# Graph attention and neighbour-sum layers over 6250 nodes and 100000 edges

A Trainium2 kernel in raw Bass, and a series of changes to it. Each change is traced through the code, then its result is given.

The kernel holds 6250 nodes as 49 tiles of 128 and cuts 100000 edges into 782 runs of 128, which `prepare_stage` lays out as 832 steps, each pairing a run with a tile. It fetches the index and weight rows of those steps with 39 indirect DMAs and turns them on the tensor engine. `dense_stage` multiplies node features by weights in seven batches of seven tiles. In the edge stages the gpsimd queue gathers node rows, the vector engine builds one-hot matrices, the tensor engine multiplies into rotating PSUM banks, and the vector engine folds each result into the row of `m.acc` or `m.top` that the step's tile selects. Counting semaphores order the engines; each `Signal` keeps a `base` that `past` moves on at the end of a stage.

## The inputs

The reference program's inputs, by name, type and shape:

~~~text
x: float32 [6250, 128]
src: int32 [100000]
dst: int32 [100000]
edge_weight: float32 [100000]
L0_gnn_W: float32 [128, 128]
L0_gnn_att_src: float32 [8, 16]
L0_gnn_att_dst: float32 [8, 16]
L0_gnn_bias: float32 [128]
L1_gnn_w0a: float32 [128, 256]
L1_gnn_b0a: float32 [256]
L1_gnn_w0b: float32 [256, 256]
L1_gnn_b0b: float32 [256]
L1_gnn_w1a: float32 [256, 256]
L1_gnn_b1a: float32 [256]
L1_gnn_w1b: float32 [256, 256]
L1_gnn_b1b: float32 [256]
L1_gnn_w2a: float32 [256, 128]
L1_gnn_b2a: float32 [128]
L1_gnn_w2b: float32 [128, 128]
L1_gnn_b2b: float32 [128]
L2_gnn_W: float32 [128, 128]
L2_gnn_att_src: float32 [4, 32]
L2_gnn_att_dst: float32 [4, 32]
L2_gnn_gat_bias: float32 [128]
L2_gnn_skip_W: float32 [128, 128]
L2_gnn_skip_b: float32 [128]
L2_gnn_ln_g: float32 [128]
L2_gnn_ln_b: float32 [128]
L3_gnn_W1: float32 [128, 128]
L3_gnn_b1: float32 [128]
L3_gnn_W2: float32 [128, 128]
L3_gnn_b2: float32 [128]
L3_gnn_W3: float32 [128, 128]
L3_gnn_b3: float32 [128]
~~~

## The kernel

This version passes the check below. Parts that the changes do not touch are left out, as marked.

~~~python
from contextlib import ExitStack
import concourse.bass as bass
from concourse import mybir
fp32 = mybir.dt.float32
i32 = mybir.dt.int32
ALU = mybir.AluOpType
ACT = mybir.ActivationFunctionType
AX = mybir.AxisListType
DVE_ONLY = [mybir.EngineType.DVE]
P = 128
N = 6250
D = 128
E = 100000
TILES = -(-N // P)
NPAD = TILES * P
RUNS = -(-E // P)
EPAD = RUNS * P
U = 16
GROUP = 64
GROUPS = -(-(RUNS + TILES - 1) // GROUP)
STEPS = GROUPS * GROUP
TURNS = STEPS // U
BATCH = 7
BATCHES = TILES // BATCH
HID = 256
ACCW = HID + 1
BIG = 1e30
LN_EPS = 1e-5
SOFTMAX_EPS = 1e-16
SLOPE = 0.2
SELU_SCALE = 1.0507009873554805
SELU_ALPHA = 1.6732632423543772
COUNT_ROWS = 125
COUNT_COLS = E // COUNT_ROWS
assert TILES % BATCH == 0 and COUNT_ROWS * COUNT_COLS == E and STEPS % U == 0
class Signal:
    def __init__(self, nc, name):
        self.sem = nc.alloc_semaphore(name)
        self.base = 0
    def at(self, n):
        return self.base + n
    def past(self, n):
        self.base += n
class Memory:
    def __init__(self, nc, ctx):
        def sb(name, shape, dt=fp32):
            return ctx.enter_context(nc.sbuf_tensor(name, shape, dt))
        self.nc = nc
        self.rows = {w: nc.dram_tensor(f"rows_{w}", (NPAD, w), fp32, kind="Internal").ap()
                     for w in (4, 8, 128, 132, 136, 256)}
        self.run_dst = nc.dram_tensor("run_dst", (RUNS, P), i32, kind="Internal").ap()
        self.run_src = nc.dram_tensor("run_src", (RUNS, P), i32, kind="Internal").ap()
        self.run_weight = nc.dram_tensor("run_weight", (RUNS, P), fp32, kind="Internal").ap()
        self.tile_list = nc.dram_tensor("tile_list", (1, STEPS), i32, kind="Internal").ap()
# ... lines 55 to 75 left out
        self.onehot = sb("onehot", [P, 8, P])
        self.turned = sb("turned", [P, 4, P])
        self.here = sb("here", [P, 4, 16])
        self.logit = sb("logit", [P, 4, 8])
        self.logit2 = sb("logit2", [P, 4, 8])
        self.message = sb("message", [P, 4, 136])
        self.stage = sb("stage", [P, BATCH, HID])
        self.stageT = sb("stageT", [P, 2, BATCH * P])
        self.psum = ctx.enter_context(nc.psum_tensor("psum", [P, 8, 512], fp32))
        for name in ("chain", "achain", "loaded", "stored", "copied", "turned_up", "multiplied", "evacuated",
                     "act_turn", "dve_turn", "picked", "onehot_ready", "summed", "added", "degree_put",
                     "here_ready", "turned_ready", "turned_copied", "expanded", "logits_ready",
                     "probs_ready", "message_ready", "heads_turned", "scanned", "turned_back",
                     "maxima_copied", "present_ready", "const_ready", "indices_ready", "gate"):
            self.__dict__["s_" + name] = Signal(nc, "s_" + name)
        self.s_rows = [Signal(nc, f"s_rows_{u}") for u in range(U)]
class Chain:
    def __init__(self, engine, signal, turn=None, per_turn=0):
        self.engine, self.signal, self.turn, self.per_turn, self.n = engine, signal, turn, per_turn, 0
    def link(self, instruction):
        self.n += 1
        instruction.then_inc(self.signal.sem, 1)
        before = self.signal.at(self.n)
        if self.turn is not None:
            before = self.turn * self.per_turn + before
        self.engine.wait_ge(self.signal.sem, before)
def gate(m, engine):
    engine.sem_inc(m.s_gate.sem, 1)
def spread(vector, *shape):
    return vector.partition_broadcast(P)
def over_tiles(ap, width):
    return ap.unsqueeze(2).broadcast_to([P, TILES, width])
def over_nodes(row, width, tiles=TILES):
    return row.unsqueeze(1).broadcast_to([P, tiles, width])
def by_head(ap, heads):
    return ap.rearrange("p t (h c) -> p t h c", h=heads)
def load_stage(m, w, params, x):
    nc = m.nc
    count_dst = m.gathered[0:COUNT_ROWS, 0:4, 0:HID].rearrange("p a b -> p (a b)")[:, 0:COUNT_COLS].bitcast(i32)
    pad = EPAD - E
    with nc.Block() as block:
        @block.sync
        def _(sp):
            n = 0
            full = (TILES - 1) * P
            sp.wait_ge(m.s_const_ready.sem, m.s_const_ready.at(2))
            sp.dma_start(m.x[:, 0:TILES - 1, :], x[0:full, :].rearrange("(t p) d -> p t d", p=P)).then_inc(m.s_loaded.sem, 16)
            sp.dma_start(m.x[0:N - full, TILES - 1, :], x[full:N, :]).then_inc(m.s_loaded.sem, 16)
            sp.dma_start(count_dst, w["dst"].rearrange("(p c) -> p c", c=COUNT_COLS)).then_inc(m.s_loaded.sem, 16)
            n += 3
            whole = RUNS - 1
            for runs, name in ((m.run_dst, "dst"), (m.run_src, "src"), (m.run_weight, "edge_weight")):
                sp.dma_start(runs[0:whole, :], w[name][0:whole * P].rearrange("(r e) -> r e", e=P)).then_inc(m.s_loaded.sem, 16)
                sp.dma_start(runs[whole:RUNS, 0:P - pad], w[name][whole * P:E].rearrange("(r e) -> r e", r=1)).then_inc(m.s_loaded.sem, 16)
                n += 2
            for runs, row in ((m.run_dst, 0), (m.run_src, 1), (m.run_weight, 1)):
                source = m.pick_pad[0:1, row, 0:pad]
                if runs is m.run_weight:
                    source = source.bitcast(fp32)
                sp.dma_start(runs[whole:RUNS, P - pad:P], source).then_inc(m.s_loaded.sem, 16)
                n += 1
            for tile, source in params:
                sp.dma_start(tile, source).then_inc(m.s_loaded.sem, 16)
                n += 1
            sp.wait_ge(m.s_loaded.sem, m.s_loaded.at(16 * n))
            m.s_loaded.past(16 * n)
        @block.vector
        def _(dve):
            nc.vector.memset(m.pick_pad[0:1, 0, :], -1)
            nc.vector.memset(m.pick_pad[0:1, 1, :], 0).then_inc(m.s_const_ready.sem, 1)
            nc.vector.memset(m.ones[:, :], 1.0)
            nc.vector.memset(m.x[:, TILES - 1, :], 0.0).then_inc(m.s_const_ready.sem, 1)
        @block.gpsimd
        def _(pool):
            nc.gpsimd.memset(m.identity[:, :], 0.0).then_inc(m.s_copied.sem, 1)
            pool.wait_ge(m.s_copied.sem, m.s_copied.at(1))
            nc.gpsimd.affine_select(out=m.identity[:, :], in_=m.identity[:, :], compare_op=ALU.not_equal, fill=1.0,
                                    base=0, pattern=[[-1, P]], channel_multiplier=1)
            nc.gpsimd.iota(m.columns_i[:, :], pattern=[[1, P]], base=0, channel_multiplier=0)
            nc.gpsimd.iota(m.step_number_i[:, :], pattern=[[GROUP, GROUPS]], base=0, channel_multiplier=1)
    m.s_const_ready.past(2)
    m.s_copied.past(1)
    return count_dst
def prepare_stage(m, count_dst):
# ... lines 160 to 180 left out
    GT = [GROUP, GROUPS, TILES]
    GP = [GROUP, GROUPS, P]
    with nc.Block() as block:
        @block.vector
        def _(dve):
# ... lines 186 to 192 left out
            with dve.Fori(0, T1) as t:
                count = Chain(dve, m.s_dve_turn, t, 1)
                count.link(nc.vector.tensor_scalar(junk, dstf, bounds[0:COUNT_ROWS, bass.ds(t, 1)], 0.0, ALU.is_lt, ALU.add,
                                                   accum_out=below[0:COUNT_ROWS, bass.ds(t, 1)]))
            nc.vector.tensor_copy(number, m.columns[:, 0:TILES]).then_inc(m.s_copied.sem, 1)
            dve.wait_ge(m.s_multiplied.sem, m.s_multiplied.at(1))
            c.link(nc.vector.tensor_copy(start, m.psum[:, 0, 0:T1]))
            c.link(nc.vector.tensor_copy(start_i, start))
# ... lines 201 to 217 left out
            c.link(nc.vector.tensor_tensor(match, number[0:GROUP, :].unsqueeze(1).broadcast_to(GT),
                                           tile.unsqueeze(2).broadcast_to(GT), ALU.is_equal))
            c.link(nc.vector.tensor_tensor(match, match, lead[0:GROUP, :].unsqueeze(1).broadcast_to(GT), ALU.mult))
            c.link(nc.vector.tensor_reduce(run, match, AX.X, ALU.add))
            c.link(nc.vector.tensor_tensor(run, run, step[0:GROUP, :], ALU.add))
            c.link(nc.vector.tensor_scalar(run, run, float(RUNS - 1), None, ALU.min))
            c.link(nc.vector.tensor_copy(run_i, run))
            c.link(nc.vector.tensor_copy(tile_i, tile))
            nc.vector.tensor_scalar(tile128, tile, float(P), None, ALU.mult).then_inc(m.s_indices_ready.sem, 1)
            for u in range(3):
                dve.wait_ge(m.s_rows[u].sem, m.s_rows[u].at(16 * GROUPS))
            c.link(nc.vector.tensor_copy(row_f[:, 0], row_i["dst"]))
            c.link(nc.vector.tensor_copy(row_f[:, 1], row_i["src"]))
            c.link(nc.vector.tensor_copy(row_f[:, 2], row_i["weight"].bitcast(fp32)))
            c.link(nc.vector.memset(m.reset[:, :, 0:1], 0.0))
            c.link(nc.vector.tensor_tensor(m.reset[:, :, 1:P], row_f[:, 0, :, 1:P], row_f[:, 0, :, 0:P - 1], ALU.is_equal))
            c.link(nc.vector.memset(row_f[:, 3], 1.0))
            c.link(nc.vector.tensor_scalar(row_f[:, 3, :, 0:P - 1], m.reset[:, :, 1:P], -1.0, 1.0, ALU.mult, ALU.add))
            c.link(nc.vector.tensor_scalar(m.reset[:, :, :], m.reset[:, :, :], -1.0, BIG, ALU.add, ALU.mult))
            c.link(nc.vector.tensor_tensor(row_f[:, 0], row_f[:, 0], tile128.unsqueeze(2).broadcast_to(GP), ALU.subtract))
            c.link(nc.vector.tensor_scalar(row_f[:, 4], row_f[:, 0], float(2 * NPAD), None, ALU.add))
            c.link(nc.vector.tensor_tensor(row_f[:, 3], row_f[:, 3], row_f[:, 4], ALU.mult))
            nc.vector.tensor_scalar(row_f[:, 3], row_f[:, 3], float(-2 * NPAD), None, ALU.add).then_inc(m.s_copied.sem, 1)
            for a, target in enumerate((m.local, m.src, m.weight, m.last)):
                dve.wait_ge(m.s_turned_up.sem, m.s_turned_up.at(a + 1))
                flat = m.psum[:, 2 * a:2 * a + 2, :].rearrange("p a b -> p (a b)")[:, 0:STEPS]
                nc.vector.tensor_copy(target[:, :], flat).then_inc(m.s_evacuated.sem, 1)
            nc.vector.memset(m.acc[:, :, :], 0.0)
            m.s_chain.past(c.n)
        @block.tensor
        def _(pe):
            pe.wait_ge(m.s_copied.sem, m.s_copied.at(1))
            nc.tensor.matmul(m.psum[:, 0, 0:T1], m.ones[:, :], below[:, :], start=True, stop=True).then_inc(m.s_multiplied.sem, 1)
            pe.wait_ge(m.s_copied.sem, m.s_copied.at(2))
            for a in range(4):
                flat = m.psum[:, 2 * a:2 * a + 2, :].rearrange("p a b -> p (a b)")
                for g in range(GROUPS):
                    turned = nc.tensor.transpose(flat[:, g * GROUP:(g + 1) * GROUP], row_f[:, a, g, :], m.identity[0:GROUP, 0:GROUP])
                turned.then_inc(m.s_turned_up.sem, 1)
        @block.gpsimd
        def _(pool):
            pool.wait_ge(m.s_indices_ready.sem, m.s_indices_ready.at(1))
            for g in range(GROUPS):
                for u, (name, runs) in enumerate((("dst", m.run_dst), ("src", m.run_src), ("weight", m.run_weight_i))):
                    nc.gpsimd.indirect_dma_start(
                        row_i[name][:, g, :], None, runs, bass.IndirectOffsetOnAxis(ap=run_i[:, g:g + 1], axis=0)
                    ).then_inc(m.s_rows[u].sem, 16)
        @block.sync
        def _(sp):
            sp.wait_ge(m.s_indices_ready.sem, m.s_indices_ready.at(1))
            with nc.allow_non_contiguous_dma("a small table"):
                sp.dma_start(m.tile_list.rearrange("o (g p) -> (o p) g", p=GROUP), tile_i,
                             allow_slow_non_contiguous=True).then_inc(m.s_stored.sem, 16)
            sp.wait_ge(m.s_stored.sem, m.s_stored.at(16))
            sp.dma_start(m.tile_of[:, :], m.tile_list).then_inc(m.s_loaded.sem, 16)
            sp.wait_ge(m.s_loaded.sem, m.s_loaded.at(16))
    m.s_dve_turn.past(T1)
    m.s_copied.past(2)
    m.s_multiplied.past(1)
    m.s_indices_ready.past(1)
    for u in range(3):
        m.s_rows[u].past(16 * GROUPS)
    m.s_turned_up.past(4)
    m.s_evacuated.past(4)
    m.s_stored.past(16)
    m.s_loaded.past(16)
def dense_stage(m, source, blocks, weight, width, target, bias=None, relu=False):
    nc = m.nc
    turned = m.psum[:, 0:4, :].rearrange("p b c -> p (b c)")
    product = m.psum[:, 4:8, :].rearrange("p b c -> p (b c)")
    with nc.Block() as block:
        @block.vector
        def _(dve):
            with dve.Fori(0, BATCHES) as b:
                if True:
                    dve.wait_ge(m.s_turned_up.sem, b + m.s_turned_up.at(0))
                    nc.vector.tensor_scalar(m.stage[:, :, 0:blocks * P], source[:, bass.ds(b * BATCH, BATCH), 0:blocks * P], 1.0, None, ALU.mult).then_inc(m.s_copied.sem, 1)
                    dve.wait_ge(m.s_turned_up.sem, b + m.s_turned_up.at(1))
                    dve.wait_ge(m.s_multiplied.sem, b + m.s_multiplied.at(0))
                    nc.vector.tensor_copy(m.stageT[:, 0:blocks, :], turned[:, 0:blocks * BATCH * P].rearrange("p (k n) -> p k n", k=blocks)).then_inc(m.s_turned_copied.sem, 1)
                    dve.wait_ge(m.s_multiplied.sem, b + m.s_multiplied.at(1))
                    out = target[:, bass.ds(b * BATCH, BATCH), 0:width]
                    got = product[:, 0:BATCH * width].rearrange("p (t n) -> p t n", n=width)
                    if bias is None:
                        nc.vector.tensor_scalar(out, got, 1.0, None, ALU.mult).then_inc(m.s_evacuated.sem, 1)
                    else:
                        nc.vector.tensor_tensor(out, got, over_nodes(bias, width, BATCH), ALU.add).then_inc(m.s_evacuated.sem, 1)
                    if relu:
                        dve.wait_ge(m.s_evacuated.sem, b + m.s_evacuated.at(1))
                        nc.vector.tensor_scalar(out, out, 0.0, None, ALU.max)
        @block.tensor
        def _(pe):
            with pe.Fori(0, BATCHES) as b:
                pe.wait_ge(m.s_copied.sem, b + m.s_copied.at(1))
                for k in range(blocks):
                    for t in range(BATCH):
                        up = nc.tensor.transpose(turned[:, (k * BATCH + t) * P:(k * BATCH + t + 1) * P],
                                                 m.stage[:, t, k * P:(k + 1) * P], m.identity[:, :])
                up.then_inc(m.s_turned_up.sem, 1)
                pe.wait_ge(m.s_turned_copied.sem, b + m.s_turned_copied.at(1))
                pe.wait_ge(m.s_evacuated.sem, b + m.s_evacuated.at(0))
                for t in range(BATCH):
                    for k in range(blocks):
                        mm = nc.tensor.matmul(product[:, t * width:(t + 1) * width], m.stageT[:, k, t * P:(t + 1) * P],
                                              weight[:, k, 0:width], start=(k == 0), stop=(k == blocks - 1))
                mm.then_inc(m.s_multiplied.sem, 1)
    for s in (m.s_copied, m.s_turned_up, m.s_turned_copied, m.s_multiplied, m.s_evacuated):
        s.past(BATCHES)
def store_stage(m, stores):
    nc = m.nc
    with nc.Block() as block:
        @block.sync
        def _(sp):
            for target, source in stores:
                sp.dma_start(target.rearrange("(t p) d -> p t d", p=P), source).then_inc(m.s_stored.sem, 16)
            sp.wait_ge(m.s_stored.sem, m.s_stored.at(16 * len(stores)))
    m.s_stored.past(16 * len(stores))
def pool_gathers(m, pool, table, width):
    nc = m.nc
    half = U // 2
    with pool.Fori(0, TURNS) as i:
        for u in range(U):
            if u % half == 0:
                h = u // half
                for v in range(u, u + half):
                    pool.wait_ge(m.s_rows[v].sem, i * 16 + m.s_rows[v].at(0))
                nc.gpsimd.tensor_copy(m.pick[:, h, :], m.src[:, bass.ds(i * U + u, half)]).then_inc(m.s_picked.sem, 1)
                pool.wait_ge(m.s_picked.sem, i * 2 + m.s_picked.at(h + 1))
            pool.wait_ge(m.s_summed.sem, i * U + m.s_summed.at(u + 1))
            gate(m, pool)
            nc.gpsimd.indirect_dma_start(
                m.gathered[:, u, 0:width], None, table,
                bass.IndirectOffsetOnAxis(ap=m.pick[:, u // half, u % half:u % half + 1], axis=0)
            ).then_inc(m.s_rows[u].sem, 16)
def load_tiles(m, i):
    _, tiles = m.nc.values_load_multi_w_load_instructions(
        m.tile_of[0:1, bass.ds(i * U, U)], engines=DVE_ONLY, min_val=0, max_val=TILES,
        skip_runtime_bounds_check_because="prepare_stage counts the tiles that end before a step: 0 to TILES")
    return tiles
def tile_row(ap, tile, width):
    return ap[:, bass.ds(tile, 1), 0:width].rearrange("p o c -> p (o c)")
def sum_stage(m, table, width, weighted=False, degree=False):
    nc = m.nc
    S, L = 4, 3
    total = width + degree
    with nc.Block() as block:
        @block.gpsimd
        def _(pool):
            pool_gathers(m, pool, table, width)
        @block.vector
        def _(dve):
            dve.sem_inc(m.s_added.sem, S)
            with dve.Fori(0, TURNS) as i:
                tiles = load_tiles(m, i)
                for j in range(U + L):
                    if j < U:
                        dve.wait_ge(m.s_summed.sem, i * U + m.s_summed.at(U + j - S + 1))
                        one = (m.local[:, bass.ds(i * U + j, 1)], ALU.is_equal)
                        if weighted:
                            nc.vector.tensor_scalar(m.onehot[:, j % S, :], m.columns[:, :], one[0],
                                                    m.weight[:, bass.ds(i * U + j, 1)], one[1], ALU.mult).then_inc(m.s_onehot_ready.sem, 1)
                        else:
                            nc.vector.tensor_scalar(m.onehot[:, j % S, :], m.columns[:, :], one[0], None, one[1]).then_inc(m.s_onehot_ready.sem, 1)
                    if j >= L:
                        k = j - L
                        dve.wait_ge(m.s_summed.sem, i * U + m.s_summed.at(U + k + 1))
                        dve.wait_ge(m.s_added.sem, i * U + m.s_added.at(S + k))
                        row = tile_row(m.acc, tiles[k], total)
                        nc.vector.tensor_tensor(row, row, m.psum[:, k % S, 0:total], ALU.add).then_inc(m.s_added.sem, 1)
        if degree:
            @block.scalar
            def _(act):
                with act.Fori(0, TURNS) as i:
                    for u in range(U):
                        act.wait_ge(m.s_summed.sem, i * U + m.s_summed.at(u + 1))
                        nc.scalar.copy(m.gathered[:, u, width:width + 1], m.weight[:, bass.ds(i * U + u, 1)]).then_inc(m.s_degree_put.sem, 1)
        @block.tensor
        def _(pe):
            pe.sem_inc(m.s_summed.sem, U)
            with pe.Fori(0, TURNS) as i:
                for u in range(U):
                    pe.wait_ge(m.s_onehot_ready.sem, i * U + m.s_onehot_ready.at(u + 1))
                    pe.wait_ge(m.s_rows[u].sem, i * 16 + m.s_rows[u].at(16))
                    if degree:
                        pe.wait_ge(m.s_degree_put.sem, i * U + m.s_degree_put.at(u + 1))
                    pe.wait_ge(m.s_added.sem, i * U + m.s_added.at(u + 1))
                    nc.tensor.matmul(m.psum[:, u % S, 0:total], m.onehot[:, u % S, :], m.gathered[:, u, 0:total],
                                     start=True, stop=True).then_inc(m.s_summed.sem, 1)
    m.s_picked.past(2 * TURNS)
    m.s_summed.past(U + STEPS)
# ... lines 408 to 413 left out
def maximum_stage(m, table, heads):
    nc = m.nc
    S, L = 4, 3
    H = heads
# ... lines 418 to 420 left out
    INNER = GROUP // U
    with nc.Block() as block:
        @block.gpsimd
        def _(pool):
            with pool.Fori(0, GROUPS) as g:
                for v in range(U):
                    pool.wait_ge(m.s_rows[v].sem, g * 16 * INNER + m.s_rows[v].at(0))
                pool.wait_ge(m.s_heads_turned.sem, g + m.s_heads_turned.at(0))
                nc.gpsimd.tensor_copy(m.pick_group[:, :], m.src[:, bass.ds(g * GROUP, GROUP)]).then_inc(m.s_picked.sem, 1)
                pool.wait_ge(m.s_picked.sem, g + m.s_picked.at(1))
                gate(m, pool)
                for v in range(GROUP):
                    nc.gpsimd.indirect_dma_start(
                        arrived[:, v, :], None, table,
                        bass.IndirectOffsetOnAxis(ap=m.pick_group[:, v:v + 1], axis=0)).then_inc(m.s_rows[v % U].sem, 16)
        @block.scalar
        def _(act):
            nc.scalar.copy(maxima[:, H, :], m.ones[:, 0:GROUP]).then_inc(m.s_achain.sem, 1)
            act.wait_ge(m.s_achain.sem, m.s_achain.at(1))
            with act.Fori(0, GROUPS) as g:
                act.wait_ge(m.s_turned_back.sem, g + m.s_turned_back.at(1))
                act.wait_ge(m.s_summed.sem, g * GROUP + m.s_summed.at(S))
                nc.scalar.copy(maxima[:, 0:H, :], m.psum[:, 2, 0:H * GROUP].rearrange("p (h k) -> p h k", h=H)).then_inc(m.s_maxima_copied.sem, 1)
        @block.vector
        def _(dve):
            dve.sem_inc(m.s_added.sem, S)
            with dve.Fori(0, GROUPS) as g:
                dve.wait_ge(m.s_heads_turned.sem, g + m.s_heads_turned.at(1))
                for h in range(H):
                    dve.wait_ge(m.s_turned_back.sem, g + m.s_turned_back.at(0))
                    scan = nc.vector.tensor_tensor_scan(
                        scans[:, h, :], m.reset[:, bass.ds(g, 1), :].rearrange("p o e -> p (o e)"),
                        m.psum[0:GROUP, h // 4, h % 4 * P:(h % 4 + 1) * P], -BIG, ALU.add, ALU.max)
                scan.then_inc(m.s_scanned.sem, 1)
                with dve.Fori(0, INNER) as n:
                    i = g * INNER + n
                    tiles = load_tiles(m, i)
                    for j in range(U + L):
                        if j < U:
                            dve.wait_ge(m.s_summed.sem, i * U + m.s_summed.at(j + 1))
                            nc.vector.tensor_scalar(m.onehot[:, j % S, :], m.columns[:, :], m.last[:, bass.ds(i * U + j, 1)],
                                                    None, ALU.is_equal).then_inc(m.s_onehot_ready.sem, 1)
                        if j >= L:
                            k = j - L
                            dve.wait_ge(m.s_summed.sem, i * U + m.s_summed.at(S + k + 1))
                            dve.wait_ge(m.s_added.sem, i * U + m.s_added.at(S + k))
                            nc.vector.tensor_scalar(m.absent[:, :], m.psum[:, 4 + k % S, H:H + 1], -1.0, BIG,
                                                    ALU.add, ALU.mult).then_inc(m.s_present_ready.sem, 1)
                            dve.wait_ge(m.s_present_ready.sem, i * U + m.s_present_ready.at(k + 1))
                            row = tile_row(m.top, tiles[k], H)
                            nc.vector.scalar_tensor_tensor(row, m.psum[:, 4 + k % S, 0:H], m.absent[:, :], row,
                                                           ALU.add, ALU.max).then_inc(m.s_added.sem, 1)
        @block.tensor
        def _(pe):
            pe.sem_inc(m.s_summed.sem, S)
            with pe.Fori(0, GROUPS) as g:
                for v in range(U):
                    pe.wait_ge(m.s_rows[v].sem, g * 16 * INNER + m.s_rows[v].at(16 * INNER))
                pe.wait_ge(m.s_scanned.sem, g + m.s_scanned.at(0))
                gate(m, pe)
                for h in range(H):
                    up = nc.tensor.transpose(m.psum[0:GROUP, h // 4, h % 4 * P:(h % 4 + 1) * P], arrived[:, :, h], m.identity[:, :])
                up.then_inc(m.s_heads_turned.sem, 1)
                pe.wait_ge(m.s_scanned.sem, g + m.s_scanned.at(1))
                pe.wait_ge(m.s_maxima_copied.sem, g + m.s_maxima_copied.at(0))
                gate(m, pe)
                for h in range(H):
                    back = nc.tensor.transpose(m.psum[:, 2, h * GROUP:(h + 1) * GROUP], scans[:, h, :], m.identity[0:GROUP, 0:GROUP])
                back.then_inc(m.s_turned_back.sem, 1)
                pe.wait_ge(m.s_maxima_copied.sem, g + m.s_maxima_copied.at(1))
                gate(m, pe)
                with pe.Fori(0, INNER) as n:
                    for u in range(U):
                        pe.wait_ge(m.s_onehot_ready.sem, g * GROUP + n * U + m.s_onehot_ready.at(u + 1))
                        pe.wait_ge(m.s_added.sem, g * GROUP + n * U + m.s_added.at(u + 1))
                        nc.tensor.matmul(m.psum[:, 4 + u % S, 0:H + 1], m.onehot[:, u % S, :],
                                         maxima[:, :, bass.ds(n * U + u, 1)].rearrange("p h o -> p (h o)"),
                                         start=True, stop=True).then_inc(m.s_summed.sem, 1)
    for s in m.s_rows:
        s.past(16 * INNER * GROUPS)
# ... lines 501 to 508 left out
def attention_stage(m, table, heads):
    nc = m.nc
    H = heads
    W = D + H
    SO, S = 8, 4
    LOGITS, MESSAGE, ADD = 2, 3, 5
    with nc.Block() as block:
        @block.gpsimd
        def _(pool):
            pool_gathers(m, pool, table, W)
        @block.vector
        def _(dve):
            dve.sem_inc(m.s_added.sem, S)
            dve.sem_inc(m.s_logits_ready.sem, 2)
            with dve.Fori(0, TURNS) as i:
                tiles = load_tiles(m, i)
                def at(signal, n):
                    return i * U + signal.at(n)
                logit_chain = Chain(dve, m.s_chain, i, 3 * U)
                for j in range(U + ADD):
                    if j < U:
                        dve.wait_ge(m.s_summed.sem, at(m.s_summed, U + j - SO + 1))
                        nc.vector.tensor_scalar(m.onehot[:, j % SO, :], m.columns[:, :], m.local[:, bass.ds(i * U + j, 1)],
                                                None, ALU.is_equal).then_inc(m.s_onehot_ready.sem, 1)
                        dve.wait_ge(m.s_expanded.sem, at(m.s_expanded, j + 1))
                        nc.vector.tensor_scalar(m.here[:, j % S, 0:2 * H], tile_row(m.shift, tiles[j], 2 * H), 1.0, None, ALU.mult).then_inc(m.s_here_ready.sem, 1)
                    k = j - LOGITS
                    if 0 <= k < U:
                        s = k % S
                        nodes = m.psum[:, 6 + k % 2, 0:2 * H]
                        dve.wait_ge(m.s_rows[k].sem, i * 16 + m.s_rows[k].at(16))
                        dve.wait_ge(m.s_expanded.sem, at(m.s_expanded, S + k + 1))
                        dve.wait_ge(m.s_probs_ready.sem, at(m.s_probs_ready, k + 1))
                        logit_chain.link(nc.vector.tensor_tensor(m.logit[:, s, 0:H], m.gathered[:, k, D:W], nodes[:, 0:H], ALU.add))
                        logit_chain.link(nc.vector.scalar_tensor_tensor(m.logit2[:, s, 0:H], m.logit[:, s, 0:H], SLOPE, m.logit[:, s, 0:H], ALU.mult, ALU.max))
                        logit_chain.link(nc.vector.tensor_tensor(m.logit[:, s, 0:H], m.logit2[:, s, 0:H], nodes[:, H:2 * H], ALU.subtract))
                        nc.vector.tensor_scalar(m.logit2[:, s, 0:H], m.logit[:, s, 0:H], 0.0, None, ALU.min).then_inc(m.s_logits_ready.sem, 1)
                    k = j - MESSAGE
                    if 0 <= k < U:
                        s = k % S
                        dve.wait_ge(m.s_probs_ready.sem, at(m.s_probs_ready, S + k + 1))
                        dve.wait_ge(m.s_summed.sem, at(m.s_summed, U + k - S + 1))
                        nc.vector.tensor_tensor(
                            m.message[:, s, 0:D].rearrange("p (h c) -> p h c", h=H),
                            m.gathered[:, k, 0:D].rearrange("p (h c) -> p h c", h=H),
                            m.message[:, s, D:W].unsqueeze(2).broadcast_to([P, H, D // H]), ALU.mult).then_inc(m.s_message_ready.sem, 1)
                    k = j - ADD
                    if 0 <= k < U:
                        dve.wait_ge(m.s_summed.sem, at(m.s_summed, U + k + 1))
                        dve.wait_ge(m.s_added.sem, at(m.s_added, S + k))
                        row = tile_row(m.acc, tiles[k], W)
                        nc.vector.tensor_tensor(row, row, m.psum[:, k % S, 0:W], ALU.add).then_inc(m.s_added.sem, 1)
        @block.scalar
        def _(act):
            act.sem_inc(m.s_turned_copied.sem, 2)
            act.sem_inc(m.s_probs_ready.sem, S)
            with act.Fori(0, TURNS) as i:
                def at(signal, n):
                    return i * U + signal.at(n)
                for j in range(U + LOGITS):
                    if j < U:
                        act.wait_ge(m.s_turned_ready.sem, at(m.s_turned_ready, j + 1))
                        act.wait_ge(m.s_expanded.sem, at(m.s_expanded, j + 1))
                        nc.scalar.copy(m.turned[:, j % S, :], m.psum[:, 4 + j % 2, 0:P]).then_inc(m.s_turned_copied.sem, 1)
                    k = j - LOGITS
                    if 0 <= k < U:
                        act.wait_ge(m.s_logits_ready.sem, at(m.s_logits_ready, 2 + k + 1))
                        act.wait_ge(m.s_summed.sem, at(m.s_summed, U + k - S + 1))
                        nc.scalar.activation(m.message[:, k % S, D:W], m.logit2[:, k % S, 0:H], ACT.Exp).then_inc(m.s_probs_ready.sem, 1)
# ... lines 578 to 582 left out
                def at(signal, n):
                    return i * U + signal.at(n)
# ... lines 585 to 614 left out
def head_stage(m, att_src, att_dst, heads, narrow, wide):
    nc = m.nc
    H = heads
# ... lines 618 to 621 left out
        def _(dve):
            c = Chain(dve, m.s_chain)
            c.link(nc.vector.tensor_tensor(m.tmp[:, :, :], h, over_nodes(att_src, D), ALU.mult))
            c.link(nc.vector.tensor_reduce(a_src, by_head(m.tmp[:, :, :], H), AX.X, ALU.add))
            c.link(nc.vector.tensor_tensor(m.tmp[:, :, :], h, over_nodes(att_dst, D), ALU.mult))
            c.link(nc.vector.memset(m.shift[:, :, :], 0.0))
            c.link(nc.vector.tensor_reduce(m.shift[:, 0:TILES, 0:H], by_head(m.tmp[:, :, :], H), AX.X, ALU.add))
            c.link(nc.vector.memset(m.top[:, :, :], 0.0))
            c.link(nc.vector.tensor_copy(m.top[:, 0:TILES, 0:H], a_src))
            m.s_chain.past(c.n)
        @block.sync
        def _(sp):
            sp.wait_ge(m.s_chain.sem, m.s_chain.at(0))
            sp.dma_start(narrow.rearrange("(t p) d -> p t d", p=P), a_src).then_inc(m.s_stored.sem, 16)
            sp.dma_start(wide.rearrange("(t p) d -> p t d", p=P), m.acc[:, 0:TILES, 0:D + H]).then_inc(m.s_stored.sem, 16)
            sp.wait_ge(m.s_stored.sem, m.s_stored.at(32))
    m.s_stored.past(32)
def shift_stage(m, heads):
    nc = m.nc
    H = heads
# ... lines 642 to 646 left out
        def _(dve):
            c = Chain(dve, m.s_chain)
            c.link(nc.vector.tensor_tensor(top, top, a_dst, ALU.add))
            c.link(nc.vector.tensor_scalar(small, top, SLOPE, None, ALU.mult))
            c.link(nc.vector.tensor_tensor(maximum, small, top, ALU.max))
            c.link(nc.vector.tensor_tensor(p, a_src, a_dst, ALU.add))
            c.link(nc.vector.tensor_scalar(small, p, SLOPE, None, ALU.mult))
            c.link(nc.vector.tensor_tensor(small, small, p, ALU.max))
            c.link(nc.vector.tensor_tensor(small, small, maximum, ALU.subtract))
            dve.wait_ge(m.s_act_turn.sem, m.s_act_turn.at(1))
            c.link(nc.vector.tensor_copy(a_src, p))
            for n in range(H):
                part = slice(n * (D // H), (n + 1) * (D // H))
                c.link(nc.vector.tensor_tensor(h[:, :, part], h[:, :, part], p[:, :, n:n + 1].broadcast_to([P, TILES, D // H]), ALU.mult))
            m.n_shift = c.n
        @block.scalar
        def _(act):
            act.wait_ge(m.s_chain.sem, m.s_chain.at(7))
            nc.scalar.activation(p, small, ACT.Exp).then_inc(m.s_act_turn.sem, 1)
    m.s_chain.past(m.n_shift)
    m.s_act_turn.past(1)
def divide_heads(m, c, heads, bias):
    nc = m.nc
    H = heads
# ... lines 671 to 690 left out
def root(m, act, n):
    act.wait_ge(m.s_dve_turn.sem, m.s_dve_turn.at(n))
    m.nc.scalar.activation(m.var[:, :], m.var[:, :], ACT.Sqrt).then_inc(m.s_act_turn.sem, 1)
# ... lines 694 to 698 left out
        def _(dve):
            c = Chain(dve, m.s_chain)
            divide_heads(m, c, 8, bias)
            nc.vector.tensor_scalar(tmp, out, 0.0, None, ALU.min).then_inc(m.s_dve_turn.sem, 1)
            dve.wait_ge(m.s_act_turn.sem, m.s_act_turn.at(1))
            c.link(nc.vector.tensor_scalar(tmp, tmp, -1.0, SELU_SCALE * SELU_ALPHA, ALU.add, ALU.mult))
            c.link(nc.vector.tensor_tensor(x, x, tmp, ALU.add))
            c.link(nc.vector.tensor_scalar(out, out, 0.0, SELU_SCALE, ALU.max, ALU.mult))
            c.link(nc.vector.tensor_tensor(x, x, out, ALU.add))
            center(m, c, dve, x)
            rescale(m, c, dve, x, 2)
            c.link(nc.vector.tensor_copy(m.acc[:, 0:TILES, 0:D], x))
            c.link(nc.vector.memset(m.acc[:, :, D:D + 1], 1.0))
            m.n = c.n
        @block.scalar
        def _(act):
            act.wait_ge(m.s_dve_turn.sem, m.s_dve_turn.at(1))
            nc.scalar.activation(tmp, tmp, ACT.Exp).then_inc(m.s_act_turn.sem, 1)
            root(m, act, 2)
# ... lines 718 to 725 left out
        def _(dve):
            c = Chain(dve, m.s_chain)
            c.link(nc.vector.tensor_scalar(m.mean[:, :], degree, 0.0, None, ALU.is_gt))
            nc.vector.tensor_scalar(m.var[:, :], degree, 1e-30, None, ALU.max).then_inc(m.s_dve_turn.sem, 1)
            dve.wait_ge(m.s_act_turn.sem, m.s_act_turn.at(1))
            c.link(nc.vector.reciprocal(m.dinv[:, :], m.var[:, :]))
            c.link(nc.vector.tensor_tensor(m.dinv[:, :], m.dinv[:, :], m.mean[:, :], ALU.mult))
            m.n = c.n
        @block.scalar
        def _(act):
            root(m, act, 1)
# ... lines 737 to 744 left out
        def _(dve):
            c = Chain(dve, m.s_chain)
            c.link(nc.vector.tensor_tensor(out, out, over_nodes(bias, D), ALU.add))
            c.link(nc.vector.tensor_scalar(out, out, 0.0, None, ALU.max))
            m.n = c.n
# ... lines 750 to 755 left out
        def _(dve):
            c = Chain(dve, m.s_chain)
            c.link(nc.vector.tensor_tensor(x, x, m.acc[:, 0:TILES, 0:D], ALU.add))
            center(m, c, dve, x)
            rescale(m, c, dve, x, 1)
            m.n = c.n
        @block.scalar
        def _(act):
            root(m, act, 1)
# ... lines 765 to 771 left out
        def _(dve):
            c = Chain(dve, m.s_chain)
            divide_heads(m, c, 4, bias)
            m.n = c.n
# ... lines 776 to 781 left out
        def _(dve):
            c = Chain(dve, m.s_chain)
            c.link(nc.vector.tensor_tensor(out, out, m.tmp[:, :, :], ALU.add))
            c.link(nc.vector.tensor_tensor(out, out, over_nodes(skip_bias, D), ALU.add))
            center(m, c, dve, out)
            rescale(m, c, dve, out, 1)
            c.link(nc.vector.tensor_tensor(out, out, over_nodes(gain, D), ALU.mult))
            c.link(nc.vector.tensor_tensor(out, out, over_nodes(offset, D), ALU.add))
            m.n = c.n
        @block.scalar
        def _(act):
            root(m, act, 1)
# ... lines 794 to 801 left out
        def _(dve):
            c = Chain(dve, m.s_chain)
            c.link(nc.vector.tensor_tensor(out, out, over_tiles(m.dinv[:, :], D), ALU.mult))
            if bias is not None:
                c.link(nc.vector.tensor_tensor(out, out, over_nodes(bias, D), ALU.add))
            if relu:
                c.link(nc.vector.tensor_scalar(out, out, 0.0, None, ALU.max))
            m.n = c.n
# ... lines 810 to 815 left out
        def _(sp):
            sp.dma_start(out[0:full, :].rearrange("(t p) d -> p t d", p=P), m.x[:, 0:TILES - 1, :]).then_inc(m.s_stored.sem, 16)
            sp.dma_start(out[full:N, :], m.x[0:N - full, TILES - 1, :]).then_inc(m.s_stored.sem, 16)
            sp.wait_ge(m.s_stored.sem, m.s_stored.at(32))
    m.s_stored.past(32)
def build(nc, w, out):
    with ExitStack() as ctx:
        m = Memory(nc, ctx)
        def sb(name, shape, dt=fp32):
            return ctx.enter_context(nc.sbuf_tensor(name, shape, dt))
# ... lines 826 to 842 left out
        params = []
        def weight(name, inputs, width):
            blocks = inputs // P
            t = sb("w_" + name, [P, blocks, width])
            params.append((t[:, :, :], w[name].rearrange("(k p) n -> p k n", p=P)))
            return t
        def row(name, width=D):
            t = sb("r_" + name, [P, width])
            source = w[name]
            if len(source.shape) == 2:
                source = source.rearrange("h c -> (h c)")
            params.append((t[:, :], spread(source)))
            return t[:, :]
# ... lines 856 to 860 left out
        w2a, w2b = weight(g1 + "w2a", HID, D), weight(g1 + "w2b", D, D)
        b0a, b0b = row(g1 + "b0a", HID), row(g1 + "b0b", HID)
        b1a, b1b = row(g1 + "b1a", HID), row(g1 + "b1b", HID)
        b2a, b2b = row(g1 + "b2a"), row(g1 + "b2b")
        W2, skip = weight(g2 + "W", D, D), weight(g2 + "skip_W", D, D)
        s2, d2 = row(g2 + "att_src"), row(g2 + "att_dst")
        gb, sbias, lng, lnb = row(g2 + "gat_bias"), row(g2 + "skip_b"), row(g2 + "ln_g"), row(g2 + "ln_b")
        G = [weight(g3 + f"W{n}", D, D) for n in (1, 2, 3)]
        gbias = [row(g3 + f"b{n}") for n in (1, 2, 3)]
        count_dst = load_stage(m, w, params, w["x"])
        prepare_stage(m, count_dst)
        dense_stage(m, m.x, 1, W0, D, m.acc)
        head_stage(m, s0, d0, 8, m.rows[8], m.rows[136])
        maximum_stage(m, m.rows[8], 8)
        shift_stage(m, 8)
        attention_stage(m, m.rows[136], 8)
        selu_stage(m, b0)
        store_stage(m, [(m.rows[128], m.acc[:, 0:TILES, 0:D])])
        sum_stage(m, m.rows[128], D, degree=True)
# ... lines 880 to 909 left out
def kernel(**inputs):
# ... lines 911 to 915 left out
    for name, value in inputs.items():
        a = _np.ascontiguousarray(value)
        arrays[f"in_{name}"] = a
        w[name] = nc.dram_tensor(f"in_{name}", a.shape, mybir.dt.from_np(a.dtype), kind="ExternalInput").ap()
    out = nc.dram_tensor("out_x", (N, D), fp32, kind="ExternalOutput").ap()
# ... lines 921 to 923 left out
~~~

## The check

Each version is built for the chip and then run in the instruction-level simulator with its race detector on. The run must end, and the outputs must be finite and agree with the reference within bounds. A version can fail by a data race (a PSUM bank conflict among them), a semaphore race, a deadlock, NaN or inf, wrong values, a read of memory that it has not written, or a refusal by the build. The simulator fills memory that was never written with NaN and refuses most reads of bytes that still belong to an earlier tile.

## Change 1, to the kernel above

~~~diff
--- before.py
+++ after.py
@@ -224,8 +224,8 @@
             c.link(nc.vector.tensor_copy(run_i, run))
             c.link(nc.vector.tensor_copy(tile_i, tile))
             nc.vector.tensor_scalar(tile128, tile, float(P), None, ALU.mult).then_inc(m.s_indices_ready.sem, 1)
-            for u in range(3):
-                dve.wait_ge(m.s_rows[u].sem, m.s_rows[u].at(16 * GROUPS))
+            for u in range(U):
+                dve.wait_ge(m.s_rows[u].sem, m.s_rows[u].at(16 * len(range(3 * GROUPS)[u::U])))
             c.link(nc.vector.tensor_copy(row_f[:, 0], row_i["dst"]))
             c.link(nc.vector.tensor_copy(row_f[:, 1], row_i["src"]))
             c.link(nc.vector.tensor_copy(row_f[:, 2], row_i["weight"].bitcast(fp32)))
@@ -258,10 +258,10 @@
         def _(pool):
             pool.wait_ge(m.s_indices_ready.sem, m.s_indices_ready.at(1))
             for g in range(GROUPS):
-                for u, (name, runs) in enumerate((("dst", m.run_dst), ("src", m.run_src), ("weight", m.run_weight_i))):
+                for a, (name, runs) in enumerate((("dst", m.run_dst), ("src", m.run_src), ("weight", m.run_weight_i))):
                     nc.gpsimd.indirect_dma_start(
                         row_i[name][:, g, :], None, runs, bass.IndirectOffsetOnAxis(ap=run_i[:, g:g + 1], axis=0)
-                    ).then_inc(m.s_rows[u].sem, 16)
+                    ).then_inc(m.s_rows[(3 * g + a) % U].sem, 16)
         @block.sync
         def _(sp):
             sp.wait_ge(m.s_indices_ready.sem, m.s_indices_ready.at(1))
@@ -275,8 +275,8 @@
     m.s_copied.past(2)
     m.s_multiplied.past(1)
     m.s_indices_ready.past(1)
-    for u in range(3):
-        m.s_rows[u].past(16 * GROUPS)
+    for u in range(U):
+        m.s_rows[u].past(16 * len(range(3 * GROUPS)[u::U]))
     m.s_turned_up.past(4)
     m.s_evacuated.past(4)
     m.s_stored.past(16)
~~~

The change spreads the index gathers of `prepare_stage` over all `U` semaphores of `s_rows` and adjusts the waits and the `past` calls. Two things are to be checked: whether each `s_rows[u]` is raised by exactly the amount its wait in `prepare_stage` expects, and whether the bases left by `past` equal the semaphore values from which `pool_gathers` and `maximum_stage` count.

The gather of group `g` and array `a` raises `m.s_rows[(3 * g + a) % U]` by 16. `GROUPS` is 13, so the gathers are numbered 0 to 38 over 16 semaphores: those with `u` from 0 to 6 serve three gathers, those from 7 to 15 serve two. `len(range(3 * GROUPS)[u::U])` is likewise 3 and 2, so the waits ask for 48 and 32. Together that is 7 × 48 + 9 × 32 = 624 = 39 × 16. Each wait needs the full sum of its gathers, and all sixteen stand before `row_f[:, 0]` is filled from `row_i["dst"]`.

`load_stage` does not touch `s_rows`, so the bases start at 0, and `past` adds the same expression. They end at 48 or 32, the values the semaphores then hold. `maximum_stage` starts from `g * 16 * INNER + m.s_rows[v].at(0)`, which is the base at `g` = 0; its 64 gathers per group give each semaphore 4 × 16 = 64, the `16 * INNER` it counts. `pool_gathers` likewise adds 16 per slot and turn to the base.

Verdict: it passes the check.

Result: the version passed the check.

## Change 2, on top of change 1

~~~diff
--- before.py
+++ after.py
@@ -82,23 +82,59 @@
         self.stage = sb("stage", [P, BATCH, HID])
         self.stageT = sb("stageT", [P, 2, BATCH * P])
         self.psum = ctx.enter_context(nc.psum_tensor("psum", [P, 8, 512], fp32))
-        for name in ("chain", "achain", "loaded", "stored", "copied", "turned_up", "multiplied", "evacuated",
-                     "act_turn", "dve_turn", "picked", "onehot_ready", "summed", "added", "degree_put",
-                     "here_ready", "turned_ready", "turned_copied", "expanded", "logits_ready",
-                     "probs_ready", "message_ready", "heads_turned", "scanned", "turned_back",
-                     "maxima_copied", "present_ready", "const_ready", "indices_ready", "gate"):
-            self.__dict__["s_" + name] = Signal(nc, "s_" + name)
+        self.signals = []
+        def signal(name):
+            self.signals.append(Signal(nc, name))
+            return self.signals[-1]
+        self.s_chain = signal("s_chain")
+        self.s_achain = signal("s_achain")
+        self.s_loaded = signal("s_loaded")
+        self.s_stored = signal("s_stored")
+        self.s_const_ready = signal("s_const_ready")
+        self.s_copied = signal("s_copied")
+        self.s_turned_up = signal("s_turned_up")
+        self.s_turned_copied = signal("s_turned_copied")
+        self.s_multiplied = signal("s_multiplied")
+        self.s_evacuated = signal("s_evacuated")
+        self.s_act_turn = signal("s_act_turn")
+        self.s_dve_turn = signal("s_dve_turn")
+        self.s_indices_ready = signal("s_indices_ready")
+        self.s_picked = signal("s_picked")
+        self.s_onehot_ready = signal("s_onehot_ready")
+        self.s_degree_put = signal("s_degree_put")
+        self.s_summed = signal("s_summed")
+        self.s_added = signal("s_added")
+        self.s_here_ready = signal("s_here_ready")
+        self.s_turned_ready = signal("s_turned_ready")
+        self.s_expanded = signal("s_expanded")
+        self.s_logits_ready = signal("s_logits_ready")
+        self.s_probs_ready = signal("s_probs_ready")
+        self.s_message_ready = signal("s_message_ready")
+        self.s_heads_turned = signal("s_heads_turned")
+        self.s_scanned = signal("s_scanned")
+        self.s_turned_back = signal("s_turned_back")
+        self.s_maxima_copied = signal("s_maxima_copied")
+        self.s_present_ready = signal("s_present_ready")
+        self.s_gate = signal("s_gate")
         self.s_rows = [Signal(nc, f"s_rows_{u}") for u in range(U)]
 class Chain:
-    def __init__(self, engine, signal, turn=None, per_turn=0):
-        self.engine, self.signal, self.turn, self.per_turn, self.n = engine, signal, turn, per_turn, 0
+    def __init__(self, engine, done, turn=None, per_turn=0):
+        self.engine, self.done, self.turn, self.per_turn, self.n = engine, done, turn, per_turn, 0
     def link(self, instruction):
         self.n += 1
-        instruction.then_inc(self.signal.sem, 1)
-        before = self.signal.at(self.n)
+        instruction.then_inc(self.done.sem, 1)
+        before = self.done.at(self.n)
         if self.turn is not None:
             before = self.turn * self.per_turn + before
-        self.engine.wait_ge(self.signal.sem, before)
+        self.engine.wait_ge(self.done.sem, before)
+def start_stage(m):
+    with m.nc.Block() as block:
+        @block.sync
+        def _(sp):
+            for raised in m.signals:
+                if raised is not m.s_loaded and raised is not m.s_stored:
+                    sp.sem_inc(raised.sem, 1)
+                    raised.past(1)
 def gate(m, engine):
     engine.sem_inc(m.s_gate.sem, 1)
 def spread(vector, *shape):
@@ -258,10 +294,10 @@
         def _(pool):
             pool.wait_ge(m.s_indices_ready.sem, m.s_indices_ready.at(1))
             for g in range(GROUPS):
-                for a, (name, runs) in enumerate((("dst", m.run_dst), ("src", m.run_src), ("weight", m.run_weight_i))):
+                for u, (name, runs) in enumerate((("dst", m.run_dst), ("src", m.run_src), ("weight", m.run_weight_i))):
                     nc.gpsimd.indirect_dma_start(
                         row_i[name][:, g, :], None, runs, bass.IndirectOffsetOnAxis(ap=run_i[:, g:g + 1], axis=0)
-                    ).then_inc(m.s_rows[(3 * g + a) % U].sem, 16)
+                    ).then_inc(m.s_rows[u].sem, 16)
         @block.sync
         def _(sp):
             sp.wait_ge(m.s_indices_ready.sem, m.s_indices_ready.at(1))
@@ -867,6 +903,7 @@
         gb, sbias, lng, lnb = row(g2 + "gat_bias"), row(g2 + "skip_b"), row(g2 + "ln_g"), row(g2 + "ln_b")
         G = [weight(g3 + f"W{n}", D, D) for n in (1, 2, 3)]
         gbias = [row(g3 + f"b{n}") for n in (1, 2, 3)]
+        start_stage(m)
         count_dst = load_stage(m, w, params, w["x"])
         prepare_stage(m, count_dst)
         dense_stage(m, m.x, 1, W0, D, m.acc)
~~~

The change creates the signals one by one, renames a `Chain` field, adds `start_stage` to raise most signals once, and indexes the `s_rows` increments in `prepare_stage` by `u`. Two things are to be checked: whether every signal raised in `start_stage` has a base matching its semaphore, and whether the gathers raise each `s_rows[u]` by what the vector engine's waits and `past` expect.

`start_stage` walks the 30 entries of `m.signals` and skips `s_loaded` and `s_stored`. For each of the other 28, `sp.sem_inc(raised.sem, 1)` is paired with `raised.past(1)`, so value 1 meets base 1 and every `at(n)` shifts by one. `s_rows` is built outside that list and stays at 0 on both sides. This place holds.

In `prepare_stage` the gathers now raise `m.s_rows[u]` with `u` only 0, 1 or 2, once per group: 13 × 16 = 208 each. The vector engine keeps the waits of the version it starts from, which ask for 16 × 3 = 48 at `u` = 0. Thirteen `dst` gathers feed `s_rows[0]` with no wait between them, so any 48 of the 208 increments open that wait. The Trainium skill's DMA page says that such a partial count does not tell which transfer landed. That is a semaphore race on `s_rows[0]`.

A second fault stands behind it: `s_rows[3]` to `s_rows[15]` are waited for and never raised here. The wait on `s_rows[0]` comes first in the vector engine's order.

Verdict: it fails with a semaphore race.

Result: the version failed with a semaphore race.

~~~text
SemaphoreRace: DVE (I-267) waits for semaphore $130 s_rows_0 >= 48, which can be met by Pool (I-369) (incremented it to 16), Pool (I-378) (incremented it to 32), Pool (I-387) (incremented it to 48) and also by Pool (I-405) (incremented it to 80), Pool (I-414) (incremented it to 96), Pool (I-423) (incremented it to 112): on hardware the wait may pass after either.
~~~

## Change 3, to the kernel above

~~~diff
--- before.py
+++ after.py
@@ -242,7 +242,6 @@
                 dve.wait_ge(m.s_turned_up.sem, m.s_turned_up.at(a + 1))
                 flat = m.psum[:, 2 * a:2 * a + 2, :].rearrange("p a b -> p (a b)")[:, 0:STEPS]
                 nc.vector.tensor_copy(target[:, :], flat).then_inc(m.s_evacuated.sem, 1)
-            nc.vector.memset(m.acc[:, :, :], 0.0)
             m.s_chain.past(c.n)
         @block.tensor
         def _(pe):
@@ -291,7 +290,7 @@
             with dve.Fori(0, BATCHES) as b:
                 if True:
                     dve.wait_ge(m.s_turned_up.sem, b + m.s_turned_up.at(0))
-                    nc.vector.tensor_scalar(m.stage[:, :, 0:blocks * P], source[:, bass.ds(b * BATCH, BATCH), 0:blocks * P], 1.0, None, ALU.mult).then_inc(m.s_copied.sem, 1)
+                    nc.vector.tensor_copy(m.stage[:, :, 0:blocks * P], source[:, bass.ds(b * BATCH, BATCH), 0:blocks * P]).then_inc(m.s_copied.sem, 1)
                     dve.wait_ge(m.s_turned_up.sem, b + m.s_turned_up.at(1))
                     dve.wait_ge(m.s_multiplied.sem, b + m.s_multiplied.at(0))
                     nc.vector.tensor_copy(m.stageT[:, 0:blocks, :], turned[:, 0:blocks * BATCH * P].rearrange("p (k n) -> p k n", k=blocks)).then_inc(m.s_turned_copied.sem, 1)
@@ -299,7 +298,7 @@
                     out = target[:, bass.ds(b * BATCH, BATCH), 0:width]
                     got = product[:, 0:BATCH * width].rearrange("p (t n) -> p t n", n=width)
                     if bias is None:
-                        nc.vector.tensor_scalar(out, got, 1.0, None, ALU.mult).then_inc(m.s_evacuated.sem, 1)
+                        nc.vector.tensor_copy(out, got).then_inc(m.s_evacuated.sem, 1)
                     else:
                         nc.vector.tensor_tensor(out, got, over_nodes(bias, width, BATCH), ALU.add).then_inc(m.s_evacuated.sem, 1)
                     if relu:
~~~

The change removes the memset of `m.acc` from `prepare_stage` and turns two multiplications by 1.0 in `dense_stage` into `tensor_copy`. Two things are to be checked: whether `tensor_copy` delivers to `m.stage` and `target` the values that the multiplication did, and whether every element of `m.acc` that later stages read, the row at index `TILES` included, has been written first.

Both copies take the operands of the multiplications they replace: `source` into `m.stage`, and `product` in PSUM into `target`. A finite fp32 value times 1.0 is itself, and the increments of `s_copied` and `s_evacuated` stay attached. This place holds.

The removed memset wrote `m.acc[:, :, :]`, every row. `dense_stage` writes `target[:, bass.ds(b * BATCH, BATCH), 0:width]` for `b` from 0 to 6, which is rows 0 to 48. `load_tiles` admits 0 to `TILES`, and `TILES` is 49. `GROUPS` provides for `RUNS + TILES - 1` = 830 steps and rounds up to 832, so the last two steps lie behind all 49 tiles and carry tile 49.

In `attention_stage`, `row = tile_row(m.acc, tiles[k], W)` then names row 49, and `nc.vector.tensor_tensor(row, row, m.psum[:, k % S, 0:W], ALU.add)` reads it as an input before any printed line has written it. That is a read of unwritten memory in `m.acc`. The printed stores of `m.acc` take `0:TILES`, so on a chip the stale row would reach none of them; the check refuses the read itself.

Verdict: it reads memory that it has not written, or goes out of bounds.

Result: the version read memory that it had not written, or went out of bounds.

~~~text
RuntimeError: Attempt to read data for sbuf tensor acc (id: 7) accessed memory that's uninitialized
~~~
